# Rewrite of the ORDER table: per-engine step order and chunk lags for all five engines

A Trainium2 kernel in raw Bass, reviewed for correctness before it was run.

## The reference

~~~python
import numpy as np
import jax
import jax.numpy as jnp
def _softmax(x, axis=-1):
    return jax.nn.softmax(x, axis=axis)
def _gelu(x):
    return jax.nn.gelu(x, approximate=True)
def _silu(x):
    return jax.nn.silu(x)
def _sigmoid(x):
    return jax.nn.sigmoid(x)
def _layernorm(x, axis=-1, eps=1e-05):
    m = jnp.mean(x, axis=axis, keepdims=True)
    v = jnp.var(x, axis=axis, keepdims=True)
    return (x - m) / jnp.sqrt(v + eps)
def _scatter_add(tgt, idx, src, axis=0):
    return tgt.at[idx].add(src)
def _segment_sum(src, seg, n):
    return jax.ops.segment_sum(src, seg, n)
kernel_name = 'mk_lm_tower_d1_tok_ids1024_r4_38f841'
def setup_inputs(seed: int=0):
    np.random.seed(seed)
    _w = jnp.asarray
    def _rec_inputs():
        import jax
        import jax.numpy as jnp
        _rk = jax.random.key(seed)
        x = jax.random.randint(jax.random.fold_in(_rk, 1), (16, 256), 0, 31999, jnp.int32)
        return x
    x = _rec_inputs()
    def _L0_tok_setup():
        import jax, jax.numpy as jnp
        import numpy as np
        VOCAB = 8000
        HIDDEN = 256
        key = jax.random.key(seed)
        k1, k2, k3 = jax.random.split(key, 3)
        inputs = jax.random.randint(k1, (4, 1024), 0, VOCAB, dtype=jnp.int32)
        w0 = jax.random.normal(k2, (VOCAB, 2 * HIDDEN), dtype=jnp.float32) * (2 * HIDDEN) ** (-0.5)
        w1 = jax.random.normal(k3, (2 * HIDDEN, HIDDEN), dtype=jnp.float32) * HIDDEN ** (-0.5)
        return {'inputs': inputs, 'w0': w0, 'w1': w1}
    _L0_tok_all = _L0_tok_setup()
    _L0_tok_in = {k: v for k, v in _L0_tok_all.items() if k in ('w0', 'w1')}
    del _L0_tok_all
    def _L0_attn_setup():
        import jax, jax.numpy as jnp
        import numpy as np
        B, T, D = (8, 512, 256)
        FF = 4 * D
        EPS = 1e-05
        def layer_norm(x, g, b):
            mu = jnp.mean(x, axis=-1, keepdims=True)
            var = jnp.var(x, axis=-1, keepdims=True)
            return (x - mu) * jax.lax.rsqrt(var + EPS) * g + b
        def token_shift(x):
            return jnp.pad(x, ((0, 0), (1, 0), (0, 0)))[:, :-1]
        def wkv_scan(k, v, time_decay, time_first):
            w = -jnp.exp(time_decay)
            u = time_first
            def step(carry, kv):
                aa, bb, pp = carry
                kt, vt = kv
                ww = u + kt
                p = jnp.maximum(pp, ww)
                e1 = jnp.exp(pp - p)
                e2 = jnp.exp(ww - p)
                out = (e1 * aa + e2 * vt) / (e1 * bb + e2)
                ww2 = pp + w
                p2 = jnp.maximum(ww2, kt)
                e1b = jnp.exp(ww2 - p2)
                e2b = jnp.exp(kt - p2)
                return ((e1b * aa + e2b * vt, e1b * bb + e2b, p2), out)
            z = jnp.zeros((k.shape[0], k.shape[2]), k.dtype)
            init = (z, z, jnp.full_like(z, -1e+38))
            _, outs = jax.lax.scan(step, init, (jnp.moveaxis(k, 1, 0), jnp.moveaxis(v, 1, 0)))
            return jnp.moveaxis(outs, 0, 1)
        key = jax.random.key(seed)
        ks = jax.random.split(key, 20)
        rn = lambda k, s, sc=0.02: jax.random.normal(k, s, jnp.float32) * sc
        return {'x': jax.random.normal(ks[0], (B, T, D), jnp.float32), 'ln1_g': jnp.ones((D,), jnp.float32), 'ln1_b': jnp.zeros((D,), jnp.float32), 'ln2_g': jnp.ones((D,), jnp.float32), 'ln2_b': jnp.zeros((D,), jnp.float32), 'tm_mix_k': jax.random.uniform(ks[1], (D,), jnp.float32), 'tm_mix_v': jax.random.uniform(ks[2], (D,), jnp.float32), 'tm_mix_r': jax.random.uniform(ks[3], (D,), jnp.float32), 'time_decay': rn(ks[4], (D,), 1.0), 'time_first': rn(ks[5], (D,), 0.5), 'wk': rn(ks[6], (D, D)), 'wv': rn(ks[7], (D, D)), 'wr': rn(ks[8], (D, D)), 'wo': rn(ks[9], (D, D)), 'cm_mix_k': jax.random.uniform(ks[10], (D,), jnp.float32), 'cm_mix_r': jax.random.uniform(ks[11], (D,), jnp.float32), 'cwk': rn(ks[12], (D, FF)), 'cwv': rn(ks[13], (FF, D)), 'cwr': rn(ks[14], (D, D))}
    _L0_attn_all = _L0_attn_setup()
    _L0_attn_in = {k: v for k, v in _L0_attn_all.items() if k in ('ln1_g', 'ln1_b', 'ln2_g', 'ln2_b', 'tm_mix_k', 'tm_mix_v', 'tm_mix_r', 'time_decay', 'time_first', 'wk', 'wv', 'wr', 'wo', 'cm_mix_k', 'cm_mix_r', 'cwk', 'cwv', 'cwr')}
    del _L0_attn_all
    def _L0_ffn_setup():
        import jax, jax.numpy as jnp
        import numpy as np
        BLOCK = 16
        _GRID = jnp.array([0.0, 0.5, 1.0, 1.5, 2.0, 3.0, 4.0, 6.0], dtype=jnp.float32)
        _MID = jnp.array([0.25, 0.75, 1.25, 1.75, 2.5, 3.5, 5.0], dtype=jnp.float32)
        def fp4_quant_dequant(x):
            shape = x.shape
            xb = x.reshape(shape[:-1] + (shape[-1] // BLOCK, BLOCK))
            scale = jnp.max(jnp.abs(xb), axis=-1, keepdims=True) / 6.0
            scale = jnp.maximum(scale, jnp.float32(1e-12))
            xn = xb / scale
            idx = jnp.searchsorted(_MID, jnp.abs(xn))
            q = _GRID[idx] * jnp.sign(xn) * scale
            return q.reshape(shape)
        def fp4_linear(x, w):
            xq = fp4_quant_dequant(x)
            wq = fp4_quant_dequant(w)
            return jnp.einsum('bsk,nk->bsn', xq, wq)
        key = jax.random.key(seed)
        k1, k2, k3, k4 = jax.random.split(key, 4)
        H, I = (256, 704)
        x = jax.random.normal(k1, (4, 1024, H), dtype=jnp.float32)
        w_gate = jax.random.normal(k2, (I, H), dtype=jnp.float32) * 0.02
        w_up = jax.random.normal(k3, (I, H), dtype=jnp.float32) * 0.02
        w_down = jax.random.normal(k4, (H, I), dtype=jnp.float32) * 0.02
        return {'x': x, 'w_gate': w_gate, 'w_up': w_up, 'w_down': w_down}
    _L0_ffn_all = _L0_ffn_setup()
    _L0_ffn_in = {k: v for k, v in _L0_ffn_all.items() if k in ('w_gate', 'w_up', 'w_down')}
    del _L0_ffn_all
    return {'x': x, 'L0_tok_w0': _L0_tok_in['w0'], 'L0_tok_w1': _L0_tok_in['w1'], 'L0_attn_ln1_g': _L0_attn_in['ln1_g'], 'L0_attn_ln1_b': _L0_attn_in['ln1_b'], 'L0_attn_ln2_g': _L0_attn_in['ln2_g'], 'L0_attn_ln2_b': _L0_attn_in['ln2_b'], 'L0_attn_tm_mix_k': _L0_attn_in['tm_mix_k'], 'L0_attn_tm_mix_v': _L0_attn_in['tm_mix_v'], 'L0_attn_tm_mix_r': _L0_attn_in['tm_mix_r'], 'L0_attn_time_decay': _L0_attn_in['time_decay'], 'L0_attn_time_first': _L0_attn_in['time_first'], 'L0_attn_wk': _L0_attn_in['wk'], 'L0_attn_wv': _L0_attn_in['wv'], 'L0_attn_wr': _L0_attn_in['wr'], 'L0_attn_wo': _L0_attn_in['wo'], 'L0_attn_cm_mix_k': _L0_attn_in['cm_mix_k'], 'L0_attn_cm_mix_r': _L0_attn_in['cm_mix_r'], 'L0_attn_cwk': _L0_attn_in['cwk'], 'L0_attn_cwv': _L0_attn_in['cwv'], 'L0_attn_cwr': _L0_attn_in['cwr'], 'L0_ffn_w_gate': _L0_ffn_in['w_gate'], 'L0_ffn_w_up': _L0_ffn_in['w_up'], 'L0_ffn_w_down': _L0_ffn_in['w_down']}
def reference(x, L0_tok_w0, L0_tok_w1, L0_attn_ln1_g, L0_attn_ln1_b, L0_attn_ln2_g, L0_attn_ln2_b, L0_attn_tm_mix_k, L0_attn_tm_mix_v, L0_attn_tm_mix_r, L0_attn_time_decay, L0_attn_time_first, L0_attn_wk, L0_attn_wv, L0_attn_wr, L0_attn_wo, L0_attn_cm_mix_k, L0_attn_cm_mix_r, L0_attn_cwk, L0_attn_cwv, L0_attn_cwr, L0_ffn_w_gate, L0_ffn_w_up, L0_ffn_w_down):
    import jax
    import jax.numpy as jnp
    def _L0_tok_ref(inputs, w0, w1):
        import jax, jax.numpy as jnp
        import numpy as np
        VOCAB = 8000
        HIDDEN = 256
        x = w0[inputs]
        emb = jnp.einsum('blk,kh->blh', x, w1)
        mask = (inputs != 0).astype(emb.dtype)
        emb = emb * mask[..., None]
        emb = emb * HIDDEN ** 0.5
        return emb
    def _L0_attn_ref(x, ln1_g, ln1_b, ln2_g, ln2_b, tm_mix_k, tm_mix_v, tm_mix_r, time_decay, time_first, wk, wv, wr, wo, cm_mix_k, cm_mix_r, cwk, cwv, cwr):
        import jax, jax.numpy as jnp
        import numpy as np
        B, T, D = (8, 512, 256)
        FF = 4 * D
        EPS = 1e-05
        def layer_norm(x, g, b):
            mu = jnp.mean(x, axis=-1, keepdims=True)
            var = jnp.var(x, axis=-1, keepdims=True)
            return (x - mu) * jax.lax.rsqrt(var + EPS) * g + b
        def token_shift(x):
            return jnp.pad(x, ((0, 0), (1, 0), (0, 0)))[:, :-1]
        def wkv_scan(k, v, time_decay, time_first):
            w = -jnp.exp(time_decay)
            u = time_first
            def step(carry, kv):
                aa, bb, pp = carry
                kt, vt = kv
                ww = u + kt
                p = jnp.maximum(pp, ww)
                e1 = jnp.exp(pp - p)
                e2 = jnp.exp(ww - p)
                out = (e1 * aa + e2 * vt) / (e1 * bb + e2)
                ww2 = pp + w
                p2 = jnp.maximum(ww2, kt)
                e1b = jnp.exp(ww2 - p2)
                e2b = jnp.exp(kt - p2)
                return ((e1b * aa + e2b * vt, e1b * bb + e2b, p2), out)
            z = jnp.zeros((k.shape[0], k.shape[2]), k.dtype)
            init = (z, z, jnp.full_like(z, -1e+38))
            _, outs = jax.lax.scan(step, init, (jnp.moveaxis(k, 1, 0), jnp.moveaxis(v, 1, 0)))
            return jnp.moveaxis(outs, 0, 1)
        h = layer_norm(x, ln1_g, ln1_b)
        hx = token_shift(h)
        k = jnp.einsum('btd,de->bte', h * tm_mix_k + hx * (1.0 - tm_mix_k), wk)
        v = jnp.einsum('btd,de->bte', h * tm_mix_v + hx * (1.0 - tm_mix_v), wv)
        r = jax.nn.sigmoid(jnp.einsum('btd,de->bte', h * tm_mix_r + hx * (1.0 - tm_mix_r), wr))
        wkv = wkv_scan(k, v, time_decay, time_first)
        x = x + jnp.einsum('btd,de->bte', r * wkv, wo)
        h = layer_norm(x, ln2_g, ln2_b)
        hx = token_shift(h)
        kk = jnp.einsum('btd,df->btf', h * cm_mix_k + hx * (1.0 - cm_mix_k), cwk)
        kk = jnp.square(jax.nn.relu(kk))
        rr = jax.nn.sigmoid(jnp.einsum('btd,de->bte', h * cm_mix_r + hx * (1.0 - cm_mix_r), cwr))
        x = x + rr * jnp.einsum('btf,fd->btd', kk, cwv)
        return x
    def _L0_ffn_ref(x, w_gate, w_up, w_down):
        import jax, jax.numpy as jnp
        import numpy as np
        BLOCK = 16
        _GRID = jnp.array([0.0, 0.5, 1.0, 1.5, 2.0, 3.0, 4.0, 6.0], dtype=jnp.float32)
        _MID = jnp.array([0.25, 0.75, 1.25, 1.75, 2.5, 3.5, 5.0], dtype=jnp.float32)
        def fp4_quant_dequant(x):
            shape = x.shape
            xb = x.reshape(shape[:-1] + (shape[-1] // BLOCK, BLOCK))
            scale = jnp.max(jnp.abs(xb), axis=-1, keepdims=True) / 6.0
            scale = jnp.maximum(scale, jnp.float32(1e-12))
            xn = xb / scale
            idx = jnp.searchsorted(_MID, jnp.abs(xn))
            q = _GRID[idx] * jnp.sign(xn) * scale
            return q.reshape(shape)
        def fp4_linear(x, w):
            xq = fp4_quant_dequant(x)
            wq = fp4_quant_dequant(w)
            return jnp.einsum('bsk,nk->bsn', xq, wq)
        gate = fp4_linear(x, w_gate)
        y = fp4_linear(x, w_up)
        h = jax.nn.silu(gate) * y
        return fp4_linear(h, w_down)
    h = _L0_tok_ref(x, L0_tok_w0, L0_tok_w1)
    h = h + _L0_attn_ref(_layernorm(h, axis=-1), L0_attn_ln1_g, L0_attn_ln1_b, L0_attn_ln2_g, L0_attn_ln2_b, L0_attn_tm_mix_k, L0_attn_tm_mix_v, L0_attn_tm_mix_r, L0_attn_time_decay, L0_attn_time_first, L0_attn_wk, L0_attn_wv, L0_attn_wr, L0_attn_wo, L0_attn_cm_mix_k, L0_attn_cm_mix_r, L0_attn_cwk, L0_attn_cwv, L0_attn_cwr)
    h = h + _L0_ffn_ref(_layernorm(h, axis=-1), L0_ffn_w_gate, L0_ffn_w_up, L0_ffn_w_down)
    return h
_drawn_inputs = setup_inputs
def setup_inputs(seed=0):
    import zlib
    import numpy as np
    out = dict(_drawn_inputs(seed))
    spreads = {'L0_attn_ln1_g': (1.0, 0.6),
     'L0_attn_ln1_b': (0.0, 0.8),
     'L0_attn_ln2_g': (1.0, 0.6),
     'L0_attn_ln2_b': (0.0, 0.8)}
    factors = {'L0_attn_tm_mix_k': 8.0,
     'L0_attn_tm_mix_v': 8.0,
     'L0_attn_tm_mix_r': 8.0,
     'L0_attn_time_decay': 8.0,
     'L0_attn_time_first': 8.0,
     'L0_attn_wk': 8.0,
     'L0_attn_wr': 8.0,
     'L0_attn_cm_mix_k': 8.0,
     'L0_attn_cm_mix_r': 8.0,
     'L0_attn_cwk': 2.795,
     'L0_attn_cwv': 2.991,
     'L0_attn_cwr': 8.0,
     'L0_ffn_w_gate': 8.593,
     'L0_ffn_w_up': 3.476,
     'L0_ffn_w_down': 3.246}
    for name, (base, spread) in spreads.items():
        noise = np.random.default_rng([zlib.crc32(name.encode()), seed]).standard_normal(out[name].shape)
        drawn = base * np.exp(spread * noise) if base else spread * noise
        out[name] = jnp.asarray(drawn.astype(out[name].dtype))
    for name, factor in factors.items():
        out[name] = (out[name] * factor).astype(out[name].dtype)
    return out
~~~

## The kernel before

This version passed the check below.

Parts that the change does not touch are left out, as marked.

~~~python
from contextlib import ExitStack
import concourse.bass as bass
from concourse import mybir
F32 = mybir.dt.float32
F32R = mybir.dt.float32r
I32 = mybir.dt.int32
U32 = mybir.dt.uint32
ALU = mybir.AluOpType
ACT = mybir.ActivationFunctionType
AX_X = mybir.AxisListType.X
P = 128
SEQS, T = 16, 256
D = 256
H = D // P
VOCAB, E = 8000, 512
KE = E // P
FF = 1024
KF = FF // P
INTER = 704
GJ = INTER * H // P
KI = 6
WIDE = KI * P
TAIL = INTER - (KI - 1) * P
BLOCK = 16
CHUNK = T
CHUNKS = SEQS
NT = SEQS * T // P
TILES = CHUNK // P
ROW = T + 1
EPS = 1e-5
NEVER = -1e38
BEYOND = 40.0
UNROLL = 2
KEPT = 4
SPREAD = (2.0**22 / 6.0)**0.5
MAGIC = 5461.0 * 2.0**10
NUDGE = 1.0 - 2.0**-22
ORDER = {
    "pe": [("c_turn1", 5), ("c_down", 5), ("b_cols", 2), ("a_v", 1), ("c_up1", 4), ("a_r", 1), ("a_turn0", 0),
        ("w_turn0", -3), ("w_par", -4), ("c_turn0", 4), ("b_key0", 2), ("a_turn1", 0), ("b_key1", 2), ("a_emb", 0),
        ("b_key2", 2), ("w_turn1", 0), ("w_turn2", 1), ("b_key3", 2), ("b_gate", 2), ("b_value", 2), ("a_cols", 0),
        ("c_cols", 3), ("b_out", 1), ("c_up0", 3), ("a_k", 0)],
    "act": [("a_r", 2), ("c_sq1", 5), ("w_turn1", 2), ("a_turn0", 1), ("a_turn1", 1), ("a_wkv2", 2), ("w_key", -1),
        ("b_key0", 3), ("b_key1", 3), ("a_emb", 1), ("b_key2", 3), ("b_key3", 3), ("w_sq4", 1), ("w_sq5", 1),
        ("a_y", 2), ("a_wkv3", 2), ("c_sqn", 4), ("b_gate", 3), ("a_norm", 1), ("c_turn0", 5), ("w_turn2", 2),
        ("c_cols", 4), ("a_cols", 1), ("w_sq0", -3), ("w_sq1", -3), ("a_part", 1), ("w_par", -3), ("c_up0", 4),
        ("w_sq2", -1), ("w_sq3", -1), ("w_turn0", -2), ("c_turn1", 5), ("b_norm", 2), ("c_sq0", 4), ("a_k", 1),
        ("c_norm", 3), ("b_cols", 2), ("b_part", 2), ("a_v", 1), ("b_high", 2), ("c_up1", 4), ("a_wkv1", 1)],
    "dve": [("a_wkv4", 2), ("b_value", 3), ("c_split", 4), ("c_stat", 3), ("b_x1", 2), ("a_mix", 1), ("w_par", -5),
        ("c_up0", 4), ("c_quant0", 4), ("w_scale0", -4), ("w_scale1", -4), ("w_round0", -4), ("w_round1", -4),
        ("c_down", 5), ("a_wkv1", 1), ("b_mix", 2), ("w_key", 1), ("b_low", 2), ("c_up1", 4), ("c_quant1", 4),
        ("a_wkv2", 1), ("w_split0", 0), ("a_wkv3", 1), ("a_stat", 0), ("c_norm", 3), ("w_split1", 1),
        ("w_scale4", 0), ("w_scale5", 0), ("w_round4", 0), ("w_round5", 0), ("w_scale2", -1), ("w_scale3", -1),
        ("w_round2", -1), ("w_round3", -1)],
    "pool": [("b_sum", 1), ("b_coef", 1), ("c_coef", 2), ("a_coef", -1), ("gather", -3)],
    "sp": [("c_down", 0)],
}
class Chunk:
    def __init__(self, base):
        self.base, self.parity = base, base % UNROLL
    def back(self, n):
        return Chunk(self.base - n)
    def exists(self):
        return 0 <= self.base < CHUNKS
class Signal:
    def __init__(self, sem, per):
        self.sem, self.per = sem, per
    def count(self, ch, n):
        return ch.base * self.per + n
def walk(name, steps):
    lags = [lag for order in ORDER.values() for _, lag in order]
    for t in range(min(lags), CHUNKS + max(lags)):
        for step, lag in ORDER[name]:
            ch = Chunk(t - lag)
            if ch.exists() and not (step[0] == "w" and ch.base > 0):
                steps[step](ch)
class Jobs:
    def __init__(self, jobs, full, emptied):
        self.full, self.emptied = full, emptied
        late = max(shift for _, _, shift in jobs)
        self.place, self.who, self.nth, done = {}, [], [], {}
        for t in range(CHUNKS + late):
            for name, who, shift in jobs:
                if 0 <= t - shift < CHUNKS:
                    self.place[name, t - shift] = len(self.who)
                    done[who] = done.get(who, 0) + 1
                    self.who.append(who)
                    self.nth.append(done[who])
    def slot(self, ch, name):
        return self.place[name, ch.base] % 2
    def emptied_by(self, engine, k):
        engine.wait_ge(self.emptied[self.who[k]], self.nth[k])
    def wait_free(self, pe, ch, name):
        k = self.place[name, ch.base] - 2
        if k >= 0:
            self.emptied_by(pe, k)
    def wait_full(self, engine, ch, name):
        if ch.exists():
            engine.wait_ge(self.full, self.place[name, ch.base] + 1)
    def wait_emptied(self, engine, ch, name):
        if ch.exists():
            self.emptied_by(engine, self.place[name, ch.base])
A_JOBS = [("xt0", "act", 0), ("xt1", "act", 0), ("e", "act", 0), ("n", "act", 0), ("k", "act", 0), ("v", "act", 0),
          ("r", "act", 0)]
B_JOBS = [("o", "dve", 0), ("t", "act", 0), ("kk0", "act", 0), ("kk1", "act", 0), ("kk2", "act", 0), ("kk3", "act", 0),
          ("rr", "act", 0), ("cv", "dve", 0)]
C_JOBS = [("q", "dve", 0), ("g0", "act", 0), ("u0", "dve", 0), ("hq1", "act", 1), ("d", "dve", 1), ("g1", "act", 0),
          ("u1", "dve", 0), ("hq0", "act", 0)]
WKV = ["top", "gain", "now0", "now1", "takev", "sumv", "sum1", "newv", "numer", "denom", "near", "fix", "avg", "att"]
EXPS = ["rise0", "rise1", "fall0", "fall1", "keep", "take", "new", "log", "inv"]
QUANT, SCALED = 7, 4
WPARTS = 2
MIX_A, MIX_B = ("mix_k", "mix_v", "mix_r"), ("cmix_k", "cmix_r")
PARAMS = ["ln1_g", "ln1_b", "ln2_g", "ln2_b", "mix_k", "mix_v", "mix_r", "time_decay", "time_first", "cmix_k", "cmix_r"]
MIXES = PARAMS.index("mix_k")
LOG_EXP = "natural_log_exp_and_others"
def between(first, last):
    names = [step for step, _ in ORDER["act"]]
    a, b = names.index(first), names.index(last)
    return names[a:b] if a < b else names[a:] + names[:b]
RELOAD = ["rise0"] + ["log"] * any(step in between("a_wkv1", "a_wkv3") for step in ("a_r", "b_gate", "c_up0", "c_up1"))
def build(nc, x, tok_w0, tok_w1, params, wk, wv, wr, wo, cwk, cwv, cwr, w_gate, w_up, w_down, out):
    out_tiles = out.rearrange("s (u p) d -> p (s u) d", p=P)
    with ExitStack() as ctx:
        def sb(name, shape, dt=F32):
            return ctx.enter_context(nc.sbuf_tensor(name, shape, dt))
        def psum(name, shape):
            return ctx.enter_context(nc.psum_tensor(name, shape, F32))
        def sem(name):
            return ctx.enter_context(nc.semaphore(name))
        def signal(name, per):
            return Signal(sem(name), per)
        ident = sb("ident", [P, P])
        power = sb("power", [P, 1])
        ids_col = sb("ids_col", [P, 2, NT])
        ids_now = sb("ids_now", [P, UNROLL, TILES], U32)
        mask_now = sb("mask_now", [P, UNROLL, TILES])
        par = sb("par", [P, len(PARAMS), H])
        par_rows = sb("par_rows", [len(PARAMS) * H, P])
        rest = sb("rest", [P, len(PARAMS) - MIXES, H])
        decay = sb("decay", [P, 2, H])
        w1_s = sb("w1_s", [P, KE, D])
        kvr_s = sb("kvr_s", [P, 3, H, D])
        wo_s = sb("wo_s", [P, H, D])
        cwr_s = sb("cwr_s", [P, H, D])
        cwk_hi = sb("cwk_hi", [P, H, FF], F32R)
        cwk_lo = sb("cwk_lo", [P, H, FF], F32R)
        cwv_s = sb("cwv_s", [P, KF, D])
        up_hi = sb("up_hi", [P, 2, H, INTER], F32R)
        up_lo = sb("up_lo", [P, 2, H, INTER], F32R)
        downT = sb("downT", [P, KI, D])
        def col(name, d):
            k = PARAMS.index(name)
            return par[:, k, d:d + 1]
        def flat(t):
            return t.rearrange("p a b -> p (a b)")
        rows = sb("rows", [P, UNROLL, TILES, E])
        rowsT = sb("rowsT", [P, TILES, KE, P])
        h0 = sb("h0", [P, UNROLL, TILES, D])
        mv_a = sb("mv_a", [P, UNROLL, TILES, 2])
        sc_a = sb("sc_a", [P, UNROLL, 10, TILES])
        norm = sb("norm", [P, TILES, D])
        y = sb("y", [P, UNROLL, TILES, D])
        hT = sb("hT", [P, UNROLL, H, ROW])
        mix = sb("mix", [P, UNROLL, 3, H, T])
        kT = sb("kT", [P, H, T])
        vT = sb("vT", [P, H, T])
        rT = sb("rT", [P, UNROLL, H, T])
        top = sb("top", [P, H, ROW])
        keep = sb("keep", [P, H, ROW])
        take = sb("take", [P, H, ROW])
        takev = sb("takev", [P, H, ROW])
        e_new = sb("e_new", [P, H, T])
        numer = sb("numer", [P, H, T])
        attT = rT
        x1 = sb("x1", [P, TILES, D])
        mv_b = sb("mv_b", [P, TILES, 2])
        sc_b = sb("sc_b", [P, 4, TILES])
        hT2 = sb("hT2", [P, UNROLL, H, ROW])
        mix2 = sb("mix2", [P, 2, H, T])
        key_hi = sb("key_hi", [P, H, T], F32R)
        key_lo = sb("key_lo", [P, H, T], F32R)
        rr = sb("rr", [P, TILES, D])
        kkT = sb("kkT", [P, KF, T])
        h1 = sb("h1", [P, KEPT, TILES, D])
        stat_a, stat_b, stat_c = (sb(f"stat_{s}", [P, TILES, 6]) for s in "abc")
        mv_c = sb("mv_c", [P, UNROLL, TILES, 2])
        sc_c = sb("sc_c", [P, UNROLL, 4, TILES])
        normc = sb("normc", [P, TILES, D])
        xq_hi = sb("xq_hi", [P, H, T], F32R)
        xq_lo = sb("xq_lo", [P, H, T], F32R)
        hq = sb("hq", [P, TILES, WIDE])
        square = sb("square", [P, INTER], F32R)
        scales = sb("scales", [P, 1, 2, INTER // BLOCK])
        hqT = sb("hqT", [P, TILES, KI, P])
        ids_f = hq[0:NT, 0, 0:3 * P].rearrange("n (a p) -> n a p", a=3)
        ids_i = hq[0:NT, 0, 3 * P:4 * P].bitcast(I32)
        square_w = (square[:], hq[:, 1, 0:INTER].bitcast(F32R))
        scales_w = flat(normc)[:, 0:WPARTS * 2 * (INTER // BLOCK)].rearrange("p (k s b) -> p k s b", k=WPARTS, s=2)
        raw_key = h1[:].rearrange("p n t d -> p (n t d)").rearrange("p (h n) -> p h n", h=H)
        raw_gate = flat(kkT)[:, 0:GJ * P].rearrange("p (j d) -> p j d", d=P)
        raw_up = sb("raw_up", [P, GJ, P])[:]
        raw_down = hqT[:].rearrange("p s k n -> p s (k n)")
        raw = (raw_gate, raw_up)
        def halves(k, n):
            if k == 2:
                return raw_down[:, n, 0:INTER]
            return flat(raw[k])[:, n * INTER:(n + 1) * INTER]
        psA = psum("psA", [P, 2, 512])
        psB = psum("psB", [P, 2, 512])
        psC = psum("psC", [P, 2, 2, 512])
        s_ids, s_par, s_w1, s_kvr, s_w = sem("s_ids"), sem("s_par"), sem("s_w1"), sem("s_kvr"), sem("s_w")
        s_raw = [sem(f"s_raw{k}") for k in range(4)]
        s_passed = sem("s_passed")
        s_ident, s_idf, s_idt, s_idc = sem("s_ident"), sem("s_idf"), sem("s_idt"), sem("s_idc")
        s_pad, s_turned, s_cols, s_decay = sem("s_pad"), sem("s_turned"), sem("s_cols"), sem("s_decay")
        s_wq, s_wt, s_wc, s_ws, s_wd = sem("s_wq"), sem("s_wt"), sem("s_wc"), sem("s_ws"), sem("s_wd")
        s_key, s_sq = sem("s_key"), sem("s_sq")
        ids_cut = signal("ids_cut", 2)
        rows_in = [[sem(f"rows_in{u}{q}") for q in range(TILES)] for u in range(UNROLL)]
        a_act = sem("a_act")
        A = Jobs(A_JOBS, sem("a_full"), {"act": a_act})
        b_act, b_dve = sem("b_act"), sem("b_dve")
        B = Jobs(B_JOBS, sem("b_full"), {"act": b_act, "dve": b_dve})
        c_act, c_dve = sem("c_act"), sem("c_dve")
        C = Jobs(C_JOBS, sem("c_full"), {"act": c_act, "dve": c_dve})
        a_stat, b_stat, c_stat = (signal(f"{s}_stat", 2 * TILES) for s in "abc")
        a_coef, b_coef, c_coef = signal("a_coef", 7), signal("b_coef", 4), signal("c_coef", 4)
        a_norm, a_y, b_norm, c_norm = (signal(n, TILES) for n in ("a_norm", "a_y", "b_norm", "c_norm"))
        a_part, b_part = signal("a_part", 6), signal("b_part", 4)
        a_mixed, b_mixed = signal("a_mixed", 6), signal("b_mixed", 4)
        wkv, wkv_exp = signal("wkv", len(WKV)), signal("wkv_exp", len(EXPS))
        b_sum, b_fin = signal("b_sum", 1), signal("b_fin", 1)
        kk_done = signal("kk_done", KF // 2)
        b_high, b_low = signal("b_high", 1), signal("b_low", 1)
        c_high = signal("c_high", 1)
        quant = signal("quant", QUANT * (1 + TILES))
        squared = signal("squared", 1 + TILES)
        stored = [sem(f"stored{k}") for k in range(KEPT)]
        def at(engine, sig, ch, n):
            if ch.exists():
                engine.wait_ge(sig.sem, sig.count(ch, n))
        def hold(engine, sig, ch, n):
            if ch.exists():
                at(engine, sig, ch, n)
                engine.sem_inc(s_passed, 1)
        def six(ps):
            return ps.rearrange("p b n -> p (b n)")[:, 0:WIDE].rearrange("p (k n) -> p k n", n=P)
        def turned_part(m, d):
            first, last = 8 * d * P // H, min(8 * d + 8, GJ) * P // H
            return slice(first, last), psC[:, d].rearrange("p b n -> p (b n)")[:, 0:(last - first) * H].rearrange("p (n h) -> p h n", h=H)
        def mine(ch):
            return h1[:, ch.base % KEPT]
        def quantise(dve, parts, sem, count, squared, stages=range(QUANT)):
            n = len(parts)
            def blocks(t, nb):
# ... lines 257 to 284 left out
        @block.sync
        def _(sp):
            sp.dma_start(ids_i, x.rearrange("s (u p) -> (s u) p", p=P)).then_inc(s_ids, 16)
            sp.dma_start(w1_s[:], tok_w1.rearrange("(k p) d -> p k d", p=P)).then_inc(s_w1, 16)
            for q in range(TILES):
                sp.wait_ge(rows_in[0][q], 16)
            for k, w in enumerate((wk, wv, wr)):
                sp.dma_start(kvr_s[:, k], w.rearrange("(k p) d -> p k d", p=P)).then_inc(s_kvr, 16)
            for q in range(TILES):
                sp.wait_ge(rows_in[1][q], 16)
            for k, w in enumerate((w_gate, w_up)):
                sp.dma_start(raw[k], w.rearrange("n (h d) -> (n h) d", h=H).rearrange("(j p) d -> p j d", p=P)).then_inc(s_raw[k], 16)
            sp.dma_start(raw_key, cwk.rearrange("(k p) d -> p k d", p=P)).then_inc(s_raw[3], 16)
            sp.dma_start(raw_down[:, :, 0:INTER], w_down.rearrange("(h p) n -> p h n", p=P)).then_inc(s_raw[2], 16)
            for dst, w in ((wo_s, wo), (cwr_s, cwr), (cwv_s, cwv)):
                sp.dma_start(dst[:], w.rearrange("(k p) d -> p k d", p=P)).then_inc(s_w, 16)
            def store(ch):
                C.wait_emptied(sp, ch, "d")
                sp.dma_start(out_tiles[:, TILES * ch.base:TILES * (ch.base + 1), :], mine(ch)).then_inc(stored[ch.base % KEPT], 16)
            walk("sp", {"c_down": store})
            for k in range(KEPT):
                sp.wait_ge(stored[k], 16 * (CHUNKS // KEPT))
        @block.gpsimd
        def _(pool):
            nc.gpsimd.memset(power[:], -0.5).then_inc(s_ident, 1)
            nc.gpsimd.memset(ident[:], 0.0).then_inc(s_ident, 1)
            pool.wait_ge(s_ident, 2)
            nc.gpsimd.affine_select(out=ident[:], in_=ident[:], compare_op=ALU.not_equal, fill=1.0, base=0,
                                    pattern=[[-1, P]], channel_multiplier=1).then_inc(s_ident, 1)
# ... lines 314 to 316 left out
            nc.gpsimd.memset(hq[:, :, INTER:WIDE], 0.0).then_inc(s_pad, 1)
            pool.wait_ge(s_idc, 1)
            def gather(ch):
                s = ch.parity
                A.wait_full(pool, ch.back(2), "xt1")
                A.wait_emptied(pool, ch.back(2), "e")
                here = slice(TILES * ch.base, TILES * (ch.base + 1))
                nc.gpsimd.tensor_copy(ids_now[:, s, :], ids_col[:, 0, here]).then_inc(ids_cut.sem, 1)
                nc.gpsimd.tensor_copy(mask_now[:, s, :], ids_col[:, 1, here]).then_inc(ids_cut.sem, 1)
                hold(pool, ids_cut, ch, 2)
                for q in range(TILES):
                    pool.indirect_dma_start(rows[:, s, q, :], None, tok_w0,
                                            bass.IndirectOffsetOnAxis(ap=ids_now[:, s, q:q + 1], axis=0)
                                            ).then_inc(rows_in[s][q], 16)
            def coefficients(ch, sc, mv, coef):
                nc.gpsimd.tensor_scalar(sc[:, 0], mv[:, :, 1], EPS, None, ALU.add).then_inc(coef.sem, 1)
                nc.gpsimd.tensor_scalar(sc[:, 2], mv[:, :, 0], -1.0, None, ALU.mult).then_inc(coef.sem, 1)
                at(pool, coef, ch, 1)
                nc.gpsimd.tensor_tensor(sc[:, 1], sc[:, 0], power[:].to_broadcast([P, TILES]), ALU.pow).then_inc(coef.sem, 1)
                at(pool, coef, ch, 3)
                nc.gpsimd.tensor_tensor(sc[:, 3], sc[:, 2], sc[:, 1], ALU.mult).then_inc(coef.sem, 1)
            def coef_a(ch):
                mv, sc = mv_a[:, ch.parity], sc_a[:, ch.parity]
                hold(pool, a_stat, ch, 2 * TILES)
                hold(pool, a_norm, ch.back(2), TILES)
                hold(pool, a_y, ch.back(2), TILES)
                nc.gpsimd.tensor_scalar(sc[:, 0], mv[:, :, 1], 1.0 + EPS, EPS * EPS, ALU.mult, ALU.add).then_inc(a_coef.sem, 1)
                nc.gpsimd.tensor_scalar(sc[:, 2], mv[:, :, 0], -1.0, None, ALU.mult).then_inc(a_coef.sem, 1)
                at(pool, a_coef, ch, 1)
                nc.gpsimd.tensor_tensor(sc[:, 8], sc[:, 0], power[:].to_broadcast([P, TILES]), ALU.pow).then_inc(a_coef.sem, 1)
                at(pool, a_coef, ch, 3)
                nc.gpsimd.tensor_tensor(sc[:, 9], sc[:, 2], sc[:, 8], ALU.mult).then_inc(a_coef.sem, 1)
                nc.gpsimd.tensor_scalar(sc[:, 4], mv[:, :, 1], EPS, None, ALU.add).then_inc(a_coef.sem, 1)
                at(pool, a_coef, ch, 5)
                nc.gpsimd.tensor_tensor(sc[:, 1], sc[:, 4], power[:].to_broadcast([P, TILES]), ALU.pow).then_inc(a_coef.sem, 1)
                at(pool, a_coef, ch, 6)
                nc.gpsimd.tensor_tensor(sc[:, 3], sc[:, 2], sc[:, 1], ALU.mult).then_inc(a_coef.sem, 1)
            def sum_b(ch):
                if ch.base == 0:
                    pool.wait_ge(s_key, 2)
                B.wait_emptied(pool, ch, "o")
                if ch.base >= KEPT:
                    pool.wait_ge(stored[ch.base % KEPT], 16 * (ch.base // KEPT))
                    pool.sem_inc(s_passed, 1)
                nc.gpsimd.tensor_tensor(mine(ch), h0[:, ch.parity], x1[:], ALU.add).then_inc(b_sum.sem, 1)
            def coef_b(ch):
                hold(pool, b_stat, ch, 2 * TILES)
                hold(pool, b_norm, ch.back(1), TILES)
                coefficients(ch, sc_b, mv_b, b_coef)
            def coef_c(ch):
                hold(pool, c_stat, ch, 2 * TILES)
                hold(pool, c_norm, ch.back(2), TILES)
                coefficients(ch, sc_c[:, ch.parity], mv_c[:, ch.parity], c_coef)
            walk("pool", {"gather": gather, "a_coef": coef_a, "b_sum": sum_b, "b_coef": coef_b, "c_coef": coef_c})
        @block.tensor
        def _(pe):
# ... lines 373 to 407 left out
            def cols_a(ch):
                at(pe, a_norm, ch, TILES)
                columns(ch, A, "n", norm, psA[:, A.slot(ch, "n")])
            def project(name):
# ... lines 412 to 436 left out
            def cols_b(ch):
                at(pe, b_norm, ch, TILES)
                columns(ch, B, "t", x1, psB[:, B.slot(ch, "t")])
            def key(j):
                def step(ch):
                    at(pe, b_low, ch, 1)
                    if j == 0 and ch.base == 0:
                        pe.wait_ge(s_key, 2)
# ... lines 445 to 523 left out
            def each(fn, name, n):
                return {f"{name}{j}": fn(j) for j in range(n)}
            walk("pe", {**each(turn_a, "a_turn", TILES), "a_emb": emb, "a_cols": cols_a,
                        **{f"a_{w}": project(w) for w in "kvr"}, "b_out": out_b, "b_cols": cols_b,
                        "b_gate": gate_b, **each(key, "b_key", KF // 2), "b_value": value, "c_cols": cols_c,
                        **each(up, "c_up", TILES), **each(turn_c, "c_turn", TILES), "c_down": down, "w_par": parameters,
                        **each(turn_w, "w_turn", 3)})
        @block.scalar
        def _(act):
# ... lines 533 to 548 left out
            def emb(ch):
                at(act, ids_cut, ch, 2)
                at(act, b_sum, ch.back(2), 1)
                A.wait_full(act, ch, "e")
                for t in range(TILES):
# ... lines 554 to 560 left out
            def norm_a(ch):
                at(act, a_coef, ch, 4)
                A.wait_full(act, ch.back(1), "n")
                normed(ch, norm, h0[:, ch.parity], sc_a[:, ch.parity], 8, 9, a_norm)
            def y_a(ch):
                at(act, a_coef, ch, 7)
                B.wait_emptied(act, ch.back(2), "o")
                normed(ch, y[:, ch.parity], h0[:, ch.parity], sc_a[:, ch.parity], 1, 3, a_y)
            def affine(ch, dst, jobs, name, ps, g, b):
                jobs.wait_full(act, ch, name)
# ... lines 571 to 583 left out
            def part_a(ch):
                A.wait_full(act, ch.back(2), "r")
                part(ch, hT[:, ch.parity], A, "n", mix[:, ch.parity], MIX_A, a_part)
            def project(name):
                last = {"k": "gain", "v": "newv", "r": None}[name]
# ... lines 589 to 620 left out
            def norm_b(ch):
                at(act, b_coef, ch, 4)
                at(act, b_sum, ch, 1)
                normed(ch, x1, x1, sc_b, 1, 3, b_norm)
            def cols_b(ch):
                at(act, b_mixed, ch.back(2), 4)
                affine(ch, hT2[:, ch.parity], B, "t", psB[:, B.slot(ch, "t")], "ln2_g", "ln2_b")
            def part_b(ch):
                at(act, b_low, ch.back(1), 1)
                B.wait_full(act, ch.back(1), "rr")
                part(ch, hT2[:, ch.parity], B, "t", mix2, MIX_B, b_part)
            def high_b(ch):
                B.wait_full(act, ch.back(1), "kk3")
                at(act, b_mixed, ch, H)
                nc.scalar.copy(flat(key_hi), flat(mix2[:, 0])).then_inc(b_high.sem, 1)
            def key_w(_):
                act.wait_ge(s_raw[3], 16)
# ... lines 638 to 651 left out
            def norm_c(ch):
                at(act, c_coef, ch, 4)
                if ch.base == 0:
                    act.wait_ge(s_wq, QUANT * WPARTS * 3)
                C.wait_full(act, ch.back(1), "q")
                normed(ch, normc, mine(ch), sc_c[:, ch.parity], 1, 3, c_norm)
            def cols_c(ch):
                C.wait_full(act, ch.back(1), "u1")
# ... lines 660 to 699 left out
            def each(fn, name, n):
                return {f"{name}{j}": fn(j) for j in range(n)}
            walk("act", {**each(turn_a, "a_turn", TILES), "a_emb": emb, "a_norm": norm_a, "a_y": y_a, "a_cols": cols_a,
                         "a_part": part_a, **{f"a_{w}": project(w) for w in "kvr"},
                         "a_wkv1": lambda ch: exponentials(ch, EXPS[0:4]), "a_wkv2": lambda ch: exponentials(ch, EXPS[4:7]),
                         "a_wkv3": lambda ch: exponentials(ch, EXPS[7:9]), "b_norm": norm_b, "b_cols": cols_b,
                         "b_part": part_b, "w_par": parameters, "b_high": high_b, "w_key": key_w, "b_gate": gate_b, **each(key, "b_key", KF // 2),
                         "c_norm": norm_c, "c_cols": cols_c, **each(up, "c_up", TILES), **each(turn_c, "c_turn", TILES),
                         **each(turn_w, "w_turn", 3), "c_sqn": square_n, **each(square_up, "c_sq", TILES),
                         **each(square_of_w, "w_sq", 3 * WPARTS)})
        @block.vector
        def _(dve):
# ... lines 712 to 736 left out
            def emb(ch):
                at(dve, a_coef, ch.back(2), 7)
                A.wait_emptied(dve, ch, "e")
                statistics(ch, h0[:, ch.parity], stat_a, mv_a[:, ch.parity], a_stat)
            def shifted_mix(ch, src, dst, params, parts, sig):
                for w, m in enumerate(params):
# ... lines 743 to 747 left out
            def mix_a(ch):
                shifted_mix(ch, hT[:, ch.parity], mix[:, ch.parity], MIX_A, a_part, a_mixed)
            def wkv_a(ch, part):
                def did(name):
# ... lines 752 to 799 left out
            def out_b(ch):
                at(dve, a_y, ch, TILES)
                B.wait_full(dve, ch.back(1), "t")
                at(dve, b_coef, ch.back(1), 4)
                B.wait_full(dve, ch, "o")
                nc.vector.tensor_tensor(flat(x1), psB[:, B.slot(ch, "o")], flat(y[:, ch.parity]), ALU.add).then_inc(b_dve, 1)
                B.wait_emptied(dve, ch, "o")
                statistics(ch, x1, stat_b, mv_b, b_stat)
            def mix_b(ch):
                shifted_mix(ch, hT2[:, ch.parity], mix2, MIX_B, b_part, b_mixed)
            def low_b(ch):
                at(dve, b_high, ch, 1)
                B.wait_full(dve, ch.back(1), "kk3")
                nc.vector.tensor_tensor(flat(key_lo), flat(mix2[:, 0]), flat(key_hi).bitcast(F32), ALU.subtract
                                        ).then_inc(b_low.sem, 1)
            def key_w(_):
                dve.wait_ge(s_key, 1)
                nc.vector.tensor_tensor(cwk_lo[:], raw_key, cwk_hi[:].bitcast(F32), ALU.subtract).then_inc(s_key, 1)
            def value(ch):
                at(dve, b_sum, ch, 1)
                B.wait_emptied(dve, ch, "rr")
                B.wait_full(dve, ch, "cv")
# ... lines 822 to 824 left out
            def statistics_c(ch):
                at(dve, c_coef, ch.back(2), 4)
                at(dve, b_fin, ch, 1)
                statistics(ch, mine(ch), stat_c, mv_c[:, ch.parity], c_stat)
            def part(k, data, w, p, nb, scales=scales):
                return data, w, scales[0:p, k, 0, 0:nb], scales[0:p, k, 1, 0:nb], p, nb
            def quant_c(ch):
                at(dve, c_norm, ch, TILES)
                at(dve, quant, ch.back(1), QUANT * (1 + TILES))
                quantise(dve, [part(0, flat(normc), square[:, 0:TILES * D], P, TILES * D // BLOCK)], quant.sem,
# ... lines 835 to 886 left out
            def each(fn, name, n):
                return {f"{name}{j}": fn(j) for j in range(n)}
            walk("dve", {"a_stat": emb, "a_mix": mix_a, **{f"a_wkv{k}": lambda ch, k=k: wkv_a(ch, k) for k in range(1, 5)},
                         "b_x1": out_b, "b_mix": mix_b, "b_low": low_b, "w_key": key_w, "b_value": value, "c_stat": statistics_c,
                         "c_norm": quant_c, **each(up, "c_up", TILES), **each(quant_up, "c_quant", TILES), "c_down": down, "w_par": parameters,
                         **each(scale_w, "w_scale", 3 * WPARTS), **each(round_w, "w_round", 3 * WPARTS), **each(split_w, "w_split", 2), "c_split": split_c})
_ORDER = ["x", "L0_tok_w0", "L0_tok_w1"]
_PARAMS = ["L0_attn_ln1_g", "L0_attn_ln1_b", "L0_attn_ln2_g", "L0_attn_ln2_b", "L0_attn_tm_mix_k", "L0_attn_tm_mix_v",
           "L0_attn_tm_mix_r", "L0_attn_time_decay", "L0_attn_time_first", "L0_attn_cm_mix_k", "L0_attn_cm_mix_r"]
_WEIGHTS = ["L0_attn_wk", "L0_attn_wv", "L0_attn_wr", "L0_attn_wo", "L0_attn_cwk", "L0_attn_cwv", "L0_attn_cwr",
            "L0_ffn_w_gate", "L0_ffn_w_up", "L0_ffn_w_down"]
def kernel(**inputs):
# ... lines 899 to 903 left out
    for name in _ORDER + _PARAMS + _WEIGHTS:
        a = np.ascontiguousarray(inputs[name])
        arrays[name] = a
        aps[name] = nc.dram_tensor(name, a.shape, mybir.dt.from_np(a.dtype), kind="ExternalInput").ap()
    out = nc.dram_tensor("out", (SEQS, T, D), F32, kind="ExternalOutput").ap()
# ... lines 909 to 912 left out
~~~

## The change

The change replaces the tuned, irregular per-engine schedule with a regular three-stage software pipeline: stage A at lag 0, stage B at lag 1, stage C at lags 1, 2 and 3. Within a stage each engine walks its steps in data-flow order. The one-time weight and parameter steps move from lags of -5 to 2 into the first trip, beside the stage A work. Steps, semaphores, buffers and the PSUM job lists stay as they are.

~~~diff
--- before.py
+++ after.py
@@ -35,26 +35,21 @@
 SPREAD = (2.0**22 / 6.0)**0.5
 MAGIC = 5461.0 * 2.0**10
 NUDGE = 1.0 - 2.0**-22
 ORDER = {
-    "pe": [("c_turn1", 5), ("c_down", 5), ("b_cols", 2), ("a_v", 1), ("c_up1", 4), ("a_r", 1), ("a_turn0", 0),
-        ("w_turn0", -3), ("w_par", -4), ("c_turn0", 4), ("b_key0", 2), ("a_turn1", 0), ("b_key1", 2), ("a_emb", 0),
-        ("b_key2", 2), ("w_turn1", 0), ("w_turn2", 1), ("b_key3", 2), ("b_gate", 2), ("b_value", 2), ("a_cols", 0),
-        ("c_cols", 3), ("b_out", 1), ("c_up0", 3), ("a_k", 0)],
-    "act": [("a_r", 2), ("c_sq1", 5), ("w_turn1", 2), ("a_turn0", 1), ("a_turn1", 1), ("a_wkv2", 2), ("w_key", -1),
-        ("b_key0", 3), ("b_key1", 3), ("a_emb", 1), ("b_key2", 3), ("b_key3", 3), ("w_sq4", 1), ("w_sq5", 1),
-        ("a_y", 2), ("a_wkv3", 2), ("c_sqn", 4), ("b_gate", 3), ("a_norm", 1), ("c_turn0", 5), ("w_turn2", 2),
-        ("c_cols", 4), ("a_cols", 1), ("w_sq0", -3), ("w_sq1", -3), ("a_part", 1), ("w_par", -3), ("c_up0", 4),
-        ("w_sq2", -1), ("w_sq3", -1), ("w_turn0", -2), ("c_turn1", 5), ("b_norm", 2), ("c_sq0", 4), ("a_k", 1),
-        ("c_norm", 3), ("b_cols", 2), ("b_part", 2), ("a_v", 1), ("b_high", 2), ("c_up1", 4), ("a_wkv1", 1)],
-    "dve": [("a_wkv4", 2), ("b_value", 3), ("c_split", 4), ("c_stat", 3), ("b_x1", 2), ("a_mix", 1), ("w_par", -5),
-        ("c_up0", 4), ("c_quant0", 4), ("w_scale0", -4), ("w_scale1", -4), ("w_round0", -4), ("w_round1", -4),
-        ("c_down", 5), ("a_wkv1", 1), ("b_mix", 2), ("w_key", 1), ("b_low", 2), ("c_up1", 4), ("c_quant1", 4),
-        ("a_wkv2", 1), ("w_split0", 0), ("a_wkv3", 1), ("a_stat", 0), ("c_norm", 3), ("w_split1", 1),
-        ("w_scale4", 0), ("w_scale5", 0), ("w_round4", 0), ("w_round5", 0), ("w_scale2", -1), ("w_scale3", -1),
-        ("w_round2", -1), ("w_round3", -1)],
-    "pool": [("b_sum", 1), ("b_coef", 1), ("c_coef", 2), ("a_coef", -1), ("gather", -3)],
-    "sp": [("c_down", 0)],
+    "pe": [("a_turn0", 0), ("a_turn1", 0), ("w_par", 0), ("a_emb", 0), ("w_turn0", 0), ("a_cols", 0), ("a_k", 0), ("a_v", 0), ("a_r", 0), ("w_turn1", 0), ("w_turn2", 0),
+           ("b_out", 1), ("b_cols", 1), ("b_key0", 1), ("b_key1", 1), ("b_key2", 1), ("b_key3", 1), ("b_gate", 1), ("b_value", 1),
+           ("c_cols", 2), ("c_up0", 2), ("c_turn1", 3), ("c_down", 3), ("c_up1", 2), ("c_turn0", 2)],
+    "act": [("a_turn0", 0), ("a_turn1", 0), ("w_par", 0), ("a_emb", 0), ("w_key", 0), ("w_sq0", 0), ("w_sq1", 0), ("w_turn0", 0), ("w_sq2", 0), ("w_sq3", 0), ("a_norm", 0), ("a_y", 0), ("a_cols", 0), ("a_part", 0),
+            ("a_k", 0), ("a_v", 0), ("a_wkv1", 0), ("a_wkv2", 0), ("a_wkv3", 0), ("a_r", 0), ("w_turn1", 0), ("w_sq4", 0), ("w_sq5", 0), ("w_turn2", 0),
+            ("b_norm", 1), ("b_cols", 1), ("b_part", 1), ("b_high", 1), ("b_key0", 1), ("b_key1", 1), ("b_key2", 1), ("b_key3", 1), ("b_gate", 1),
+            ("c_norm", 2), ("c_sqn", 2), ("c_cols", 2), ("c_up0", 2), ("c_sq0", 2), ("c_turn1", 3), ("c_up1", 2), ("c_sq1", 2), ("c_turn0", 2)],
+    "dve": [("w_par", 0), ("w_key", 0), ("w_scale0", 0), ("w_scale1", 0), ("w_round0", 0), ("w_round1", 0), ("w_scale2", 0), ("w_scale3", 0), ("w_round2", 0), ("w_round3", 0), ("a_stat", 0), ("a_mix", 0), ("a_wkv1", 0), ("a_wkv2", 0), ("a_wkv3", 0), ("a_wkv4", 0),
+            ("w_split0", 0), ("w_split1", 0), ("w_scale4", 0), ("w_scale5", 0), ("w_round4", 0), ("w_round5", 0),
+            ("b_x1", 1), ("b_mix", 1), ("b_low", 1), ("b_value", 1), ("c_stat", 1), ("c_norm", 2), ("c_split", 2), ("c_up0", 2), ("c_quant0", 2),
+            ("c_down", 3), ("c_up1", 2), ("c_quant1", 2)],
+    "pool": [("gather", 0), ("a_coef", 0), ("b_sum", 1), ("b_coef", 1), ("c_coef", 1)],
+    "sp": [("c_down", 3)],
 }
 class Chunk:
     def __init__(self, base):
         self.base, self.parity = base, base % UNROLL
~~~

## The check

The check is the build for the chip, then a run in the instruction-level simulator with its race detector on. The run must end, and the outputs must be finite and agree with the reference within bounds. The ways it can end:

A. it passes
B. a data race: two accesses to the same memory (SBUF, PSUM or DRAM) that nothing orders, a PSUM bank conflict among them
C. a semaphore race: a wait that different increments can meet, or an increment or clear that is not ordered with a wait and can change what the wait sees
D. deadlock or hang: instructions wait on each other for ever, whether the build finds the cycle, the simulator stops, or the run times out
E. NaN or inf turns up in an output or on the way
F. wrong values: finite, but they differ from the reference by more than the check allows
G. a read of memory that was never written or still holds another tile's data, or an access out of bounds
H. the build refuses the kernel: no space, an operand or instruction that the hardware rules do not allow, or a check of the builder such as low-precision accumulation
I. the chip stops the program with an error

## The review, before the run

Only `ORDER` changes, so each step keeps its instructions and waits. What moves is the program order on each in-order engine, and one derived value, `RELOAD`. The main risk is a wait placed ahead of work that it depends on.

**PSUM ping-pong order.** `Jobs` fixes the slots from `A_JOBS`, `B_JOBS` and `C_JOBS`, so PE must issue in that order.
- A: xt0, xt1, e, n, k, v, r matches a_turn0, a_turn1, a_emb, a_cols, a_k, a_v, a_r.
- B: o, t, kk0..3, rr, cv matches.
- C: q, g0/u0, hq1 and d of the previous chunk, g1/u1, hq0 matches c_cols 2, c_up0 2, c_turn1 3, c_down 3, c_up1 2, c_turn0 2.

These are safe.

**Steady state.**
- `gather` of chunk t waits on xt1 and e of t-2, which is earlier work.
- `sum_b` of chunk c waits for the store of c-4. That store follows c_down at trip c-1, while b_sum runs at trip c+1.
- `RELOAD` becomes `["rise0"]`, because no step lies between a_wkv1 and a_wkv3 except a_wkv2. `LOG_EXP` holds both functions, so this looks fine.
- DVE a_wkv1..4 and ACT a_wkv1..3 alternate through `wkv` and `wkv_exp`. a_r comes after a_wkv3 on ACT and before nothing that it needs.

**Start-up, first trip.** The minimum lag is now 0, so every engine starts at t=0, and the one-time steps sit in the same trip as chunk 0.

SP does not issue all weight loads at once. After the kvr loads it runs `for q in range(TILES): sp.wait_ge(rows_in[1][q], 16)`. Only then does it load w_gate, w_up, cwk (`s_raw[3]`) and w_down. In the code shown, `rows_in[1]` is raised only by `gather`, with `s = ch.parity`, so first by `gather` of chunk 1.

Pool is now `("gather", 0), ("a_coef", 0), ...`. Its program order is gather(0), a_coef(0), gather(1). In the old table gather had lag -3 and a_coef lag -1. Gather(0) and gather(1) therefore ran at t=-3 and t=-2, before a_coef(0) at t=-1. That prefetch is gone.

The wait chain is:
1. Pool a_coef(0) runs `hold(pool, a_stat, ch, 2 * TILES)`, so it needs a_stat = 4 from DVE's a_stat(0).
2. DVE's order is w_par, w_key, w_scale0, ..., w_round3, then a_stat. DVE w_key runs `dve.wait_ge(s_key, 1)`.
3. The first `s_key` increment comes from ACT `key_w`, which begins with `act.wait_ge(s_raw[3], 16)`.
4. `s_raw[3]` comes from SP's cwk load, which is behind `rows_in[1][q] >= 16`.
5. `rows_in[1]` comes from gather(1), which is behind a_coef(0) on Pool.

That closes the cycle Pool → DVE → ACT → SP → Pool. With real values, `rows_in[0]` reaches 16 and `rows_in[1]` stays 0. `s_raw[3]` and `s_key` stay 0, and a_stat stays 0 against a wait for 4.

No other engine breaks the cycle. PE can finish a_turn0, a_turn1 and a_emb for chunk 0, and ACT can drain them, but ACT then stops in w_key. Moving w_key alone would not help: w_scale0 and w_scale1 on DVE also precede a_stat, and their raw gate data is loaded behind the same SP wait.

In the old DVE order w_scale0/1 came well before a_stat too, but the weights could arrive, because gather(1) did not wait on anything from DVE's chunk 0.

**Other faults before the stall.** The aliases `raw_key`/`h1`, `raw_gate`/`kkT` and `square_w`/`hq` are not reached before the stop. The PSUM region used by w_par is in lines not shown, and w_par now follows a_turn0 and a_turn1 on PE. A conflict there is possible but less likely than the stall. Shapes, dtypes and allocations are unchanged, so the build has nothing new to refuse.

The least trusted place is Pool's `("gather", 0), ("a_coef", 0)` against SP's wait on `rows_in[1]`.

A 3%, B 2%, C 1%, D 92%, E 0.5%, F 0.5%, G 0.5%, H 0.3%, I 0.2%.

Forecast: D

## The result

The version deadlocked.

~~~text
DeadlockException: Deadlock detected!
simulate(): machine quiescent with 48 timeline(s) still parked — deadlock:
  core 0 I-133: parked on SemWait { wait: SyncWait { sync_type: semaphore, id: 138, ant_name: Some("a_stat"), wait_mode: sem_ge_imm, wait_value: Some(4), wait_reg: None }, receive_overhead_ns: 8 }
  core 0 I-4706: parked on SemWait { wait: SyncWait { sync_type: semaphore, id: 108, ant_name: Some("s_raw3"), wait_mode: sem_ge_imm, wait_value: Some(16), wait_reg: None }, receive_overhead_ns: 8 }
  core 0 I-4708: parked on DeviceAcquire { device: Engine { engine: Activation, component: WAIT_STAGE }, role: OTHER, parts: DeviceParts { mask: 65535, mode: 0 } }
  core 0 I-4710: parked on DeviceAcquire { device: Engine { engine: Activation, component: WAIT_STAGE }, role: OTHER, parts: DeviceParts { mask: 65535, mode: 0 } }
  core 0 I-4712: parked on DeviceAcquire { device: Engine { engine: Activation, component: WAIT_STAGE }, role: OTHER, parts: DeviceParts { mask: 65535, mode: 0 } }
  core 0 I-4714: parked on DeviceAcquire { device: Engine { engine: Activation, component: WAIT_STAGE }, role: OTHER, parts: DeviceParts { mask: 65535, mode: 0 } }
  core 0 I-4716: parked on DeviceAcquire { device: Engine { engine: Activation, component: WAIT_STAGE }, role: OTHER, parts: DeviceParts { mask: 65535, mode: 0 } }
  core 0 I-4718: parked on DeviceAcquire { device: Engine { engine: Activation, component: WAIT_STAGE }, role: OTHER, parts: DeviceParts { mask: 65535, mode: 0 } }
  core 0 I-4720: parked on DeviceAcquire { device: Engine { engine: Activation, component: WAIT_STAGE }, role: OTHER, parts: DeviceParts { mask: 65535, mode: 0 } }
  core 0 I-4721: parked on DeviceAcquire { device: Engine { engine: Activation, component: WAIT_STAGE }, role: OTHER, parts: DeviceParts { mask: 65535, mode: 0 } }
  core 0 I-4727: parked on DeviceAcquire { device: Engine { engine: Activation, component: ISSUE_QUEUE }, role: OTHER, parts: DeviceParts { mask: 65535, mode: 0 } }
  core 0 I-60: parked on SemWait { wait: SyncWait { sync_type: semaphore, id: 128, ant_name: Some("rows_in10"), wait_mode: sem_ge_imm, wait_value: Some(16), wait_reg: None }, receive_overhead_ns: 0 }
  core 0 I-6714: parked on SemWait { wait: SyncWait { sync_type: semaphore, id: 123, ant_name: Some("s_key"), wait_mode: sem_ge_imm, wait_value: Some(1), wait_reg: None }, receive_overhead_ns: 7 }
  core 0 I-6716: parked on DeviceAcquire { device: Engine { engine: DVE, component: WAIT_STAGE }, role: OTHER, parts: DeviceP
~~~

## Why

The fault is the Pool list `("gather", 0), ("a_coef", 0)`, which conflicts with a wait on SP that the change leaves alone.

**Code order on each engine**
- Pool now issues gather(0), a_coef(0), then, one trip later, gather(1).
- SP issues the kvr loads, waits for `rows_in[1][q]` to reach 16, and only then issues the gate, up, cwk and w_down loads.
- ACT reaches w_key after a_emb. It starts with `act.wait_ge(s_raw[3], 16)`.
- DVE reaches w_key, then eight w_scale and w_round steps, then a_stat. Its w_key starts with `dve.wait_ge(s_key, 1)`.

**Who waits for whom**
1. Pool's a_coef(0) holds on `a_stat`. `TILES` is 2, so the count is 0·4 + 4 = 4. The holder is DVE's a_stat(0), which is later on DVE than w_key.
2. DVE's w_key waits for `s_key` 1. The holder is ACT's w_key. Its increment is in left-out lines, but DVE's own increment follows its wait, so the first one must come from elsewhere.
3. ACT's w_key waits for `s_raw[3]`. In the code shown, the holder is SP's cwk load, which is later on SP than its wait for `rows_in[1]`.
4. SP waits for `rows_in[1][0]`. The holder is gather(1), which is later on Pool than a_coef(0). This closes the cycle.

The message shows these four waits: `a_stat` at 4, `s_key` at 1, `s_raw3` at 16 and `rows_in10` at 16. The Activation and DVE `WAIT_STAGE` entries are instructions queued behind a blocked one.

**Why the old table ran**
There, Pool ran gather(0) at t=-3, gather(1) at t=-2 and a_coef(0) at t=-1. The weights were needed before a_stat(0) then too. ACT had w_key at t=-1 and a_emb(0) at t=1, and DVE's a_stat(0) waits for `e` to be emptied by that a_emb. The dependence of chunk 0's statistics on the weights is therefore not new. What is new is that gather(1) depends on chunk 0's statistics.

**A small repair (not run)**
No repair is shown. A small candidate is one entry on Pool: `("gather", -1)`.
- Pool then runs gather(0) at t=-1, and gather(1) followed by a_coef(0) at t=0.
- In gather(1), `ch.back(2)` is chunk -1, which does not exist, so its two A waits vanish. Its remaining hold is on `ids_cut`, which Pool raises itself in the same step.
- Both `rows_in[1]` semaphores can then reach 16, SP can issue the weight loads, and the four waits no longer close this cycle.
- gather(2) at t=1 waits for `xt1` and `e` of chunk 0, which the other engines issue at t=0. The buffer guards are unchanged.

This cures the cycle and does not merely silence the check, because gather(1), on which the weight loads wait, is issued before a_coef(0) can block Pool.

Dropping SP's wait for `rows_in[1]` would also cut the cycle (not run). Whether that wait protects any memory or only sets the order of transfers is not settled by the printed lines.

**Lines with no part in the cycle**
The B and C lags, the SP entry `("c_down", 3)`, the PE list and the shorter `RELOAD` are not in it.

**Not settled**
- The tool text is cut off: it announces 48 parked timelines and prints only some of them.
- It does not name the engine of each semaphore wait; those are matched through the code.
- The bodies of the w_scale, w_sq and w_turn steps are left out, so a second fault behind this one is not excluded.

## On a chip

Yes, it would hang on a chip too: each engine runs its own stream, and four of them wait on semaphores whose increments lie behind one another. The Trainium skill's page "Debugging Trainium Hangs" lists an unsatisfiable set of semaphore waits among the causes of a kernel-level hang. No chip run is shown.

## The review in hindsight

The forecast was right, and all four waits it named appear in the tool message. The deciding step was "Its program order is gather(0), a_coef(0), gather(1)", read against SP's start-up code, where the weight loads stand behind `rows_in[1]`. Checking only the steady state would have missed this fault, since SP's start-up wait for `rows_in[1]` is not among the waits listed there.

One argument rests on less than it could. The review says that in the old DVE order "w_scale0/1 came well before a_stat too". The old table shows that order, but that these steps wait for the weights rests on step bodies that are left out. The visible lines give a firmer proof: the old ACT list had w_key at lag -1 and a_emb at lag 1, and a_stat waits for `e` to be emptied. The same gap affects "Moving w_key alone would not help", which is plausible but not shown.

## What to carry to other kernels

When a schedule's lags are rewritten, write out each engine's first few trips, one-time steps included, and follow every wait to its increment across engines; a steady state that closes does not cover the start-up. Look for waits outside the table that assume a prefetch depth, as SP's wait for `rows_in[1]` assumes that chunk 1 is gathered before chunk 0's statistics are needed. The depth lies in the difference between two lags, together with the order of the two entries within a trip: here gather's lead over a_coef on Pool went from two trips to none, and no wait line changed.
